# A change to a kernel

A Trainium2 kernel in raw Bass. Each change is traced through the code before it is run; then its result is given, and at the end why.

## The inputs

From the reference program:

~~~python
kernel_name = 'mk_sandwich_d1_jaxref_r8_13f8a5'
~~~

The reference program's inputs, by name, type and shape:

~~~text
L0_attn_dense: float32 [8, 512, 128]
L0_attn_adj_rows: int32 [16384]
L0_attn_adj_cols: int32 [16384]
L0_attn_adj_vals: float32 [16384]
L0_attn_wq: float32 [128, 32]
L0_attn_wk: float32 [128, 32]
L0_attn_wv_w: float32 [128, 128]
L0_attn_wv_b: float32 [128]
L0_attn_qkv_w: float32 [128, 1536]
L0_attn_out_w: float32 [512, 128]
L0_attn_out_b: float32 [128]
L0_attn_conv_w: float32 [8, 1, 33, 1]
L0_ffn_keys: float32 [16, 128]
L0_ffn_w1: float32 [16, 512, 128]
L0_ffn_b1: float32 [16, 512]
L0_ffn_w2: float32 [16, 128, 512]
L0_ffn_b2: float32 [16, 128]
L0_ffn_rw: float32 [16, 128]
L0_ffn_rb: float32 [16]
~~~

## The kernel

This version passes the check below. Parts that the changes do not touch are left out, as marked.

~~~python
import concourse.bass as bass
from concourse import mybir
from contextlib import ExitStack
def sandwich_kernel(nc, dense, adj_rows, adj_cols, adj_vals, wq, wk, wv_w, wv_b, qkv_w, wq_t, wk_t, out_w, out_b,
                    conv_pad, keys_t, w1_t, b1_t, w2_t, b2, rw_t, rb, out):
    fp32 = mybir.dt.float32
    bf16 = mybir.dt.bfloat16
    fp16 = mybir.dt.float16
    i32 = mybir.dt.int32
    ALU = mybir.AluOpType
    ACT = mybir.ActivationFunctionType
    AX = mybir.AxisListType
    P = 128
    B, N, D = dense.shape
# ... lines 15 to 28 left out
    EG = 8
# ... lines 30 to 33 left out
    E, TOPK = keys_t.shape[1], 4
    F = w1_t.shape[2]
    FC = F // P
    EPS = 1e-5
    S = 2
    TS = T // S
    JT = TS * TOPK
    NI = JT + E - 1
    JALL, IALL = S * JT, S * NI
    XW = D + 2 * E
# ... lines 44 to 48 left out
    XR = 24
    PACE = 12
    XSEM = 12
    WR = 4
# ... lines 53 to 57 left out
    with ctx:
# ... lines 59 to 107 left out
        EDGE_OC, EDGE_OR = EDGES // 2, EDGES // 2 + NT * EG * P
        WB = F + FC
        shared = sb("shared", [P, max(EDGE_OR + EG * N, E * (WB + FC * D))])
        colb = shared[:, 0:EDGE_OC].bitcast(fp16)
        oh_c = shared[:, EDGE_OC:EDGE_OR].bitcast(bf16).rearrange("p (a c n) -> p a c n", a=2, c=NT)
        oh_r = shared[:, EDGE_OR:EDGE_OR + EG * N].bitcast(bf16).rearrange("p (a j n) -> p a j n", a=2, j=EG)
        EDGE_OR1 = EDGE_OR + EG * N // 2
        qlT, klT = [shared[:, EDGE_OR1 + i * HP * B * L:EDGE_OR1 + (i + 1) * HP * B * L]
# ... lines 116 to 119 left out
        band_up = shared[:, EDGE_OC:EDGE_OC + H * WIN].rearrange("p (h m) -> p h m", h=H)
        outT = shared[:, EDGE_OR1:EDGE_OR1 + NT * N].rearrange("p (c n) -> p c n", c=NT)
        w2_sb = shared[:, E * WB:E * (WB + FC * D)].rearrange("p (e c d) -> p e c d", e=E, c=FC)
        BH = B // S
        XL = 2 * BH * D
        xl = [m[:, a:a + n * XL // 2].rearrange("p (a b d) -> p a b d", a=n, b=BH)
              for m, a, n in ((xnT, 0, 2), (shared, WR * WB, NT))]
        sg = [m[:, a:a + 2 * XL].rearrange("p (a b d) -> p a b d", a=NT, b=BH)
              for m, a in ((xnT, XL), (shared, WR * WB + 2 * XL))]
# ... lines 129 to 156 left out
        neg = sb("neg", [P, EC])
        vals = sb("vals", [P, EC])
        colT = sb("colT", [P, EC], fp16)
        col_dram = nc.dram_tensor("col_dram", [EDGES], fp16, kind="Internal").ap()
        kv, kvr = [xnT[:, i * N:(i + 1) * N].rearrange("p (a j q) -> p a j q", a=2, j=EG) for i in range(2)]
        kvs = xnT[:, 2 * N:2 * N + EG * NS * QK].bitcast(bf16).rearrange("p (a j n q) -> p a j n q", a=2, j=EG, n=NS)
        prod = xnT[:, 4 * N:4 * N + NT * NS * QK].rearrange("p (t n q) -> p t n q", t=NT, n=NS)
        row_away = xnT[:, 6 * N:7 * N].bitcast(fp16).rearrange("p (a n) -> p a n", n=N)
        arow = xnT[0:1, 5 * N:6 * N]
        asc = sb("asc", [1, 4])
        alpha = sb("alpha", [P, NT])
        nalpha = sb("nalpha", [P, NT])
        shift = sb("shift", [P, T])
        nmr = sb("nmr", [P, T])
        attf = att[:, :, :].rearrange("p a n -> p (a n)")
        taken = [0]
        def of_att(width):
            taken[0] += width
            return attf[:, taken[0] - width:taken[0]]
        logits, tmp_e, k0, k1, k2, k3, pos_e = [of_att(TE).rearrange("p (t e) -> p t e", t=TS) for _ in range(7)]
        chosen = pos_e
        after = attf[:, 0:JT * E // 2].bitcast(bf16).rearrange("p (j e) -> p j e", e=E)
        top8 = of_att(TS * 8).rearrange("p (t k) -> p t k", t=TS)
        topi = of_att(TS * 8).bitcast(mybir.dt.uint32).rearrange("p (t k) -> p t k", t=TS)
        chosen_b = of_att(TE // 2).bitcast(bf16).rearrange("p (t e) -> p t e", t=TS)
        pos, lane, tile_of, pos_i, lane_i = [of_att(TS * TOPK).rearrange("p (t k) -> p t k", t=TS) for _ in range(5)]
        pos_i, lane_i = pos_i.bitcast(i32), lane_i.bitcast(i32)
        start_e = of_att(E)
        thr_i, thr = of_att(E).bitcast(i32), of_att(E)
        YW = 2 * D
        yk_0 = attf[:, 0:3 * TOPK * YW].rearrange("p (a k n) -> p a k n", a=3, k=TOPK)
        gates = attf[:, 3 * TOPK * YW:3 * TOPK * YW + TE].rearrange("p (t e) -> p t e", t=TS)
        x2n = sb("x2n", [P, T])
        comb = sb("comb", [P, E])
        ksq = sb("ksq", [P, E])
        lbias = sb("lbias", [P, E])
        upper = sb("upper", [P, P], bf16)
        ones_b = sb("ones_b", [P, P], bf16)
        code = sb("code", [P, T])
        row_of = sb("row_of", [P, T])
        place = sb("place", [P, JT])
        ncode = sb("ncode", [P, T])
        iota_p = sb("iota_p", [P, 1])
        blk_cmp = sb("blk_cmp", [P, E])
        blk_exp = sb("blk_exp", [P, 1])
        exp_row = sb("exp_row", [1, 2 * P], i32)
        xd = [nc.dram_tensor(f"xd{h}", [P * TS, XW], fp32, kind="Internal").ap() for h in range(S)]
        yd = nc.dram_tensor("yd", [TOPK * P * T, D], fp32, kind="Internal").ap()
        xT_ring = xnT[:, 0:2 * N].rearrange("p (a n) -> p a n", a=2)
        xrow = xnT[:, 2 * N:2 * N + TS * XW].rearrange("p (t w) -> p t w", w=XW)
        tot, cum = [xnT[:, 7 * N + i * TE:7 * N + (i + 1) * TE].rearrange("p (e t) -> p e t", e=E) for i in range(2)]
        HOT = TOPK * P // 2
        hot_lane, hot_tile, away = [[
            m[:, a:a + n * k * w // 2].bitcast(fp16).rearrange("p (a k n) -> p a k n", a=n, k=k)
            for n, (m, a) in zip(ns, at)] for ns, k, w, at in (
                (HB, TOPK, P, ((early, 0), (xnT, 0))),
                ((TS, HB[1]), TOPK, JT, ((early, 3 * SLOTS * D // 2), (xnT, HB[1] * HOT))),
                (HB, 1, P, ((early, HB[0] * HOT), (xnT, 7 * N))))]
        khots = attf[:, 2 * TE:(2 + TOPK) * TE].rearrange("p (k t e) -> p k t e", k=TOPK, t=TS)
        khot_pos = xnT[:, 0:TOPK * TE].rearrange("p (k t e) -> p k t e", k=TOPK, t=TS)
        scaled = xnT[:, 2 * N:2 * N + TS * D].rearrange("p (t d) -> p t d", d=D)
        part_of = [early[:, 2 * N + k * TE:2 * N + (k + 1) * TE].rearrange("p (t e) -> p t e", t=TS) for k in range(TOPK)]
        xgT = early[:, 0:SLOTS * D].rearrange("p (a d) -> p a d", a=SLOTS)
        yg = early[:, SLOTS * D:2 * SLOTS * D].rearrange("p (a d) -> p a d", a=SLOTS)
        idx_src, idx_dst = [early[:, 2 * SLOTS * D + i * JALL:2 * SLOTS * D + (i + 1) * JALL].bitcast(mybir.dt.uint32)
                            for i in range(2)]
        valf = value[:, :, :].rearrange("p t d -> p (t d)")
        work = [0]
        def of_work(width):
# ... lines 226 to 232 stand in the diff
        w1_now = shared[:, 0:WR * WB].rearrange("p (a f) -> p a f", a=WR)
        w1b = nc.dram_tensor("w1b", [P, E, WB], fp32, kind="Internal").ap()
        mask = [attf[:, 3 * TOPK * YW - JT * E // 2:3 * TOPK * YW].bitcast(bf16).rearrange("p (j e) -> p j e", e=E),
                sb("mask_1", [P, JT, E], bf16)]
        gT = pinv_c[:, 2 * WB + JALL:2 * WB + JALL + TE].rearrange("p (q n) -> p q n", n=P)
        YCHUNKS = TS * D // YW
        yk = shared[:, 0:TOPK * TS * D].rearrange("p (k n) -> p k n", k=TOPK)
        YCUTS = [b * NT for b in range(BH + 1)]
        Y_PE = (1, 3)
        khot = [k0, k1, k2, k3]
        topf = idx_f[:, 0, :].rearrange("p (t k) -> p t k", t=T)
        gsum = p1m
        bank = [ctx.enter_context(nc.psum_tensor(f"bank{i}", [P, 512], fp32)) for i in range(8)]
        x_in = [sem(f"x_in{i}") for i in range(4)]
        wv_in, wqkv_in, wt_in, encw_in, band_in = [sem(s) for s in (
            "wv_in", "wqkv_in", "wt_in", "encw_in", "band_in")]
        edge_in, col_moved, ffnc_in = [sem(s) for s in ("edge_in", "col_moved", "ffnc_in")]
        w_in = sem("w_in")
        const_step, const_ready = sem("const_step"), sem("const_ready")
        dve_step, act_step = sem("dve_step"), sem("act_step")
        stat_ready, std_ready, xn_ready, xnT_ps, xnT_ready, val_ps, val_ready, xl_ready = [sem(s) for s in (
            "stat_ready", "std_ready", "xn_ready", "xnT_ps", "xnT_ready", "val_ps", "val_ready", "xl_ready")]
        xl_ps, ql_ps, ql_ready, kl_ps, kl_ready, v_ps, v_ready = [sem(s) for s in (
            "xl_ps", "ql_ps", "ql_ready", "kl_ps", "kl_ready", "v_ps", "v_ready")]
        a2_ps, row_shift, row_exp = [sem(s) for s in ("a2_ps", "row_shift", "row_exp")]
        r_ps, r1_ready, r3_ready, s3_ps, s3_max, p3_ready, p3T_ps, p3T_ready, a3v_ps, a3v_ready = [sem(s) for s in (
            "r_ps", "r1_ready", "r3_ready", "s3_ps", "s3_max", "p3_ready", "p3T_ps", "p3T_ready", "a3v_ps", "a3v_ready")]
        xnT_odd, p1_ready, p1T_ps, p1T_ready = [sem(s) for s in ("xnT_odd", "p1_ready", "p1T_ps", "p1T_ready")]
        xT_ready = sem("xT_ready")
        band_ps, band_ready = sem("band_ps"), sem("band_ready")
        xT_ps, max_ready, max_ps, ohr_act = [sem(s) for s in ("xT_ps", "max_ready", "max_ps", "ohr_act")]
        pz_ps, t_ready, pzT_ready, tz_ps, zn_ps, z_ready, zT_ready = [sem(s) for s in (
            "pz_ps", "t_ready", "pzT_ready", "tz_ps", "zn_ps", "z_ready", "zT_ready")]
        m_ps, m_ready, conv_ps, outT_ready, xg_ps, enc0_ready, enc_ready = [sem(s) for s in (
            "m_ps", "m_ready", "conv_ps", "outT_ready", "xg_ps", "enc0_ready", "enc_ready")]
        encT_k_q_ps, encT_ready, q_ready, ksp_ready = [sem(s) for s in (
            "encT_k_q_ps", "encT_ready", "q_ready", "ksp_ready")]
        colT_need, colT_ps, colT_ready = [sem(s) for s in ("colT_need", "colT_ps", "colT_ready")]
        ohc_ready, ohr_ready, kg_ps, kv_ready, kvu_ready, kvr_ready, kvs_ready, g_done = [sem(s) for s in (
            "ohc_ready", "ohr_ready", "kg_ps", "kv_ready", "kvu_ready", "kvr_ready", "kvs_ready",
            "g_done")]
        alpha_ps, arow_ready, aexp_ready = [sem(s) for s in ("alpha_ps", "arow_ready", "aexp_ready")]
        alpha_ready, gated_done, sw_ready, x2_ready, norm_ready, value_sum = [sem(s) for s in (
            "alpha_ready", "gated_done", "sw_ready", "x2_ready", "norm_ready", "value_sum")]
        comb_ready, ksq_ps, logit_ps, lshift, lexp = [sem(s) for s in (
            "comb_ready", "ksq_ps", "logit_ps", "lshift", "lexp")]
        xd_done, chosen_ready, prefix_ps, bexp_ready, bexp_ps, exp_ready = [sem(s) for s in (
            "xd_done", "chosen_ready", "prefix_ps", "bexp_ready", "bexp_ps", "exp_ready")]
        hot_ready, hot_used = sem("hot_ready"), sem("hot_used")
        sorted_ready, hot_lane_ready, idx_ready = [sem(s) for s in ("sorted_ready", "hot_lane_ready", "idx_ready")]
        gates_ready, yk_used = sem("gates_ready"), sem("yk_used")
        gT_ps, gT_ready, own_ready = sem("gT_ps"), sem("gT_ready"), sem("own_ready")
        xg_in, y_out = [[sem(f"{s}{i}") for i in range(n)] for s, n in (("xg_in", XSEM), ("y_out", RING))]
        xgT_ps, xgT_ready, up_ps, h_ready, down_ps, y_ready = [sem(s) for s in (
            "xgT_ps", "xgT_ready", "up_ps", "h_ready", "down_ps", "y_ready")]
        w1_in = [sem(f"w1_in{s}") for s in range(WR)]
        yk_in, pool_done = [sem(f"yk_in{i}") for i in range(3 + len(YCUTS) - 1)], sem("pool_done")
        out_ready, out_done = sem("out_ready"), sem("out_done")
        block = ctx.enter_context(nc.Block())
        def tok(t):
            return slice(t * P, (t + 1) * P)
        def loaded(b):
            return min(b, 2 + b // 4)
        def freed(eng, sem, count):
            if count > 0:
                eng.wait_ge(sem, count)
        def step_of(n):
            return n // JT * NI + n % JT
        def tile_at(i):
            return i // NI * JT + min(i % NI, JT - 1)
        def brought(i):
            if i < NI:
# ... lines 305 to 314 left out
        def expert(eng, i):
            at = i // NI * P + i % NI
            _, e = nc.values_load_multi_w_load_instructions(
                exp_row[0:1, at:at + 1], engines=[eng.engine], min_val=0, max_val=E - 1,
                skip_runtime_bounds_check_because="the row is clamped to 0..E-1 when it is made")
            return e[0]
        def slot_of(i, e):
            return (i // NI * JT + i % NI - e) & (SLOTS - 1)
# ... lines 323 to 338 left out
        def last_sum(t):
# ... lines 340 to 342 left out
            return bank[3 if t >= T - NT // 2 else Y_PE.index(c)][:, tok(t % NT)]
# ... lines 344 to 348 left out
        def _(sp):
# ... lines 350 to 354 left out
            sp.dma_start(band_up[:, :, :], bass.AP(tensor=conv_pad.tensor, offset=0,
# ... lines 356 to 371 left out
            sp.dma_start(w1b[:, :, 0:F], w1_t).then_inc(w_in, 16)
            sp.dma_start(w1b[:, :, F:WB], b1_t).then_inc(w_in, 16)
# ... lines 374 to 382 left out
            sp.dma_start(w2_sb, w2_t).then_inc(w_in, 16)
# ... lines 384 to 392 left out
            def first_weights(i):
                e = expert(sp, i)
                freed(sp, h_ready, i - WR + 1)
                sp.dma_start(w1_now[:, i % WR, :], w1b[:, bass.ds(e, 1), :].rearrange("p a f -> p (a f)"))\
                  .then_inc(w1_in[i % WR], 16)
            def finish(i):
                j = i - NI - 16
# ... lines 400 to 402 left out
                if 0 <= j < 3 * YCHUNKS and j % 3 == 0:
                    c = j // 3
                    freed(sp, yk_used, c - 2)
# ... lines 406 to 412 left out
            for i in range(IALL):
                if i == NI:
# ... lines 415 to 418 left out
                elif i >= NI:
# ... lines 420 to 428 left out
        def _(pool):
# ... lines 430 to 498 left out
            step(pool.tensor_tensor(out=xrow[:, :, D + E:XW], in0=part_of[1][:, :, :], in1=part_of[3][:, :, :], op=ALU.add))
# ... lines 500 to 506 left out
            def rows(n):
                if n >= PACE:
                    pool.wait_ge(xgT_ps, n - PACE + 1)
                if n >= XR:
                    pool.wait_ge(own_ready, 3 * ((n - XR) // GRP) + 1)
                if n >= XSEM:
                    pool.wait_ge(xg_in[n % XSEM], 16 * (n // XSEM))
                pool.indirect_dma_start(out=xg[:, n % XR, :], out_offset=None, in_=xd[n // JT][:, :],
                                        in_offset=bass.IndirectOffsetOnAxis(ap=idx_src[:, n:n + 1], axis=0))\
                    .then_inc(xg_in[n % XSEM], 16)
            def results(m):
# ... lines 518 to 520 left out
                pool.indirect_dma_start(out=yd[:, :],
                                        out_offset=bass.IndirectOffsetOnAxis(ap=idx_dst[:, m:m + 1], axis=0),
# ... lines 523 to 545 left out
        def _(act):
# ... lines 547 to 647 left out
            def row_distances(pair, s, used=True):
                if used:
                    act.wait_ge(ohr_act, 4 * pair + 2 * s)
                for a in range(EACT):
                    ins = act.activation(row_away[:, a, :], iota_r[:, :], ACT.Abs, scale=-1.0,
                                         bias=idx_f[:, 0, bass.ds((2 * pair + s) * EG + EG - EACT + a, 1)])
# ... lines 654 to 690 left out
                weights(1, t, sg[1][:, t, :, :])
            table(1, ACT.Sqrt)
            def part_std(h, n, quarter):
                act.wait_ge(stat_ready, B + n)
                act.activation(std[:, tiles(h)], mv[:, tiles(h), 1], ACT.Sqrt, bias=eps_c[:, quarter:quarter + 1])\
                   .then_inc(std_ready, 1)
            def x2T_copy(b):
                act.wait_ge(xnT_ps, B + b + 1)
                act.activation(xT_ring[:, b % 2, :], x2T_bank(b)[:, :], ACT.Copy).then_inc(xnT_ready, 1)
            def row(t, b):
                ins = act.activation(xrow[:, t % TS, 0:D], x[:, t, :], ACT.Identity, bias=nmr[:, t:t + 1],
                                     scale=rstd[:, t:t + 1])
                if t == b * NT + NT - 1:
                    ins.then_inc(xn_ready, 1)
            def gate_exp(h):
                act.wait_ge(lshift, h + 1)
                act.activation(gates[:, :, :], gates[:, :, :], ACT.Exp).then_inc(lexp, 1)
            def hot_lanes(t):
                h, s = t // TS, t % HB[t // TS]
                freed(act, hot_used, t - HB[h] + 1)
                step(act.activation(away[h][:, s, 0, :], iota_r[:, 0:P], ACT.Abs, scale=-1.0,
                                    bias=lane[:, t % TS, TOPK - 1:TOPK]))
                act.activation(hot_lane[h][:, s, TOPK - 1, :], away[h][:, s, 0, :], ACT.Relu,
                               bias=code[:, t:t + 1], scale=ncode[:, t:t + 1]).then_inc(hot_lane_ready, 1)
            def target_parts():
                act.wait_ge(chosen_ready, 1)
                for k in range(1, TOPK):
                    act.activation(part_of[k][:, :, :], khot[k][:, :, :], ACT.Copy, scale=float(k * P * T))\
                       .then_inc(lexp, 1)
            def gT_copy(h):
                act.wait_ge(gT_ps, 5 * h + 1)
                act.activation(gT[:, :, :].rearrange("p q n -> p (q n)"), bank[4][:, TE:2 * TE], ACT.Copy)\
                   .then_inc(gT_ready, 1)
            def bias_copy(q):
                h = q // 4
                act.wait_ge(gT_ps, 5 * h + q % 4 + 2)
                act.activation(xn[:, q * NT:(q + 1) * NT, :].rearrange("p t d -> p (t d)"), bias_bank(q)[:, :],
                               ACT.Copy).then_inc(gT_ready, 1)
            act.wait_ge(const_ready, 3)
            part_std(0, 1, 1)
            for b in range(BH):
                x2T_copy(b)
            part_std(0, 2, 0)
            act.wait_ge(norm_ready, B + 1)
            for t in range(TS):
                row(t, t // NT)
            gate_exp(0)
            target_parts()
            act.wait_ge(sorted_ready, 2)
            for t in range(LANES_ACT):
                hot_lanes(t)
            gT_copy(0)
            for q in range(BH):
                bias_copy(q)
            table(2, ACT.Gelu)
            def prepare(i):
                if i in (15, 17, 19, 21):
                    x2T_copy(BH + (i - 15) // 2)
                if i == 30:
                    gate_exp(1)
                elif i == HOT_STEP:
                    act.wait_ge(sorted_ready, 5)
                if hots_of(i):
                    hot_lanes(hots_of(i))
            def finish(i):
                j = i - NI
                if j == 2:
                    gT_copy(1)
                elif j in (5, 7, 9, 11):
# ... lines 760 to 768 stand in the diff
                act.wait_ge(xgT_ps, n + 1)
                if n >= SLOTS:
                    act.wait_ge(up_ps, step_of(n - SLOTS) + E)
                act.activation(xgT[:, n % SLOTS, :], bank[n % 2][:, 0:P], ACT.Copy).then_inc(xgT_ready, 1)
            act.wait_ge(xd_done, 16)
            for n in range(brought(0)):
                xT_copy(n)
            for i in range(IALL):
                gelu(i)
                for n in range(brought(i), brought(i + 1)):
                    xT_copy(n)
                if i < NI:
                    prepare(i)
                else:
                    finish(i)
            def last_std(c):
                act.wait_ge(stat_ready, B + 6 + c)
                act.activation(std[:, (BH + c) * NT:(BH + c + 1) * NT], mv[:, (BH + c) * NT:(BH + c + 1) * NT, 1],
                               ACT.Sqrt, bias=eps_c[:, 0:1]).then_inc(std_ready, 1)
            def last_norms(c):
                act.wait_ge(norm_ready, B + 4 + c)
                for t in range((BH + c) * NT if c < BH - 1 else T - NT // 2, (BH + c + 1) * NT):
                    ins = act.activation(xn[:, t, :], last_sum(t), ACT.Identity, bias=nmr[:, t:t + 1],
                                         scale=rstd[:, t:t + 1])
                ins.then_inc(value_sum, 1)
            table(1, ACT.Sqrt)
            for c in range(BH):
                last_std(c)
                last_norms(c)
        @block.vector
        def _(dve):
            steps = [0]
            v = nc.vector
            def step(ins):
                steps[0] += 1
                ins.then_inc(dve_step, 1)
                dve.wait_ge(dve_step, steps[0])
            def row_stats(src, t, last):
                for i in t:
                    ins = v.bn_stats(stats[:, i, :], src[:, i, :])
                step(ins)
                for i in t:
                    ins = v.bn_aggr(mv[:, i, :], stats[:, i, :])
                ins.then_inc(last, 1)
            def batch(b):
                return range(b * NT, (b + 1) * NT)
            def norm(sl):
                step(v.reciprocal(rstd[:, sl], std[:, sl]))
                return v.scalar_tensor_tensor(out=nmr[:, sl], in0=mv[:, sl, 0], scalar=-1.0, in1=rstd[:, sl],
                                              op0=ALU.mult, op1=ALU.mult)
            def batch_norm(b):
                dve.wait_ge(std_ready, b + 1)
                norm(slice(b * NT, (b + 1) * NT)).then_inc(norm_ready, 1)
            def values(b):
                if b == 0:
                    dve.wait_ge(wv_in, 32)
                dve.wait_ge(val_ps, b + 1)
                v.tensor_tensor(out=value[:, b * NT:(b + 1) * NT, :],
                                in0=bank[2 + b % 2][:, :].rearrange("p (t d) -> p t d", t=NT),
                                in1=wvb_row[:, :].unsqueeze(1).broadcast_to([P, NT, D]), op=ALU.add)\
                 .then_inc(val_ready, 1)
            dve.wait_ge(const_ready, 1)
            step(v.tensor_reduce(out=ident_c[:, :], in_=ident[:, :].rearrange("p (h j) -> p j h", j=L), axis=AX.X,
                                 op=ALU.add))
            for n, c in enumerate((7.0, 15.0)):
                ins = v.tensor_scalar(identw[:, n, :, :], ident_c[:, :].unsqueeze(1).broadcast_to([P, G2, L]), c, None,
                                      ALU.mult)
            ins.then_inc(xT_ready, 1)
            def stats_of(b):
# ... lines 838 to 1015 left out
            def one_hot_cols(pair, s):
                g = 2 * pair + s
                dve.wait_ge(kg_ps, 2 * pair + s + 1)
                for c in range(NT):
                    ins = v.tensor_scalar(oh_c[:, s, c, :], colb[:, bass.ds(g * (EG * P), EG * P)],
                                          iota_c[:, c:c + 1], None, ALU.is_equal)
                ins.then_inc(ohc_ready, 1)
            def one_hot_rows(pair, s):
                g = 2 * pair + s
                dve.wait_ge(g_done, 2 * pair + s + 1)
                for j in range(EG - EACT):
                    ins = v.tensor_scalar(oh_r[:, s, j, :], iota_r[:, :], idx_f[:, 0, bass.ds(g * EG + j, 1)], None,
                                          ALU.is_equal)
                ins.then_inc(ohr_ready, 1)
            def product(pair, s):
                g = 2 * pair + s
                dve.wait_ge(kg_ps, 2 * pair + s + 3)
                v.tensor_tensor(out=kv[:, s, :, :],
                                in0=bank[s][:, 0:EG * QK].rearrange("p (j q) -> p j q", j=EG),
                                in1=vals[:, bass.ds(g * EG, EG)].unsqueeze(2).broadcast_to([P, EG, QK]),
# ... lines 1036 to 1093 left out
            def some_stats(src, t0, t1, last):
# ... lines 1095 to 1099 left out
                if last:
# ... lines 1101 to 1186 left out
            def targets(h):
# ... lines 1188 to 1191 left out
                step(v.scalar_tensor_tensor(out=xrow[:, :, D + E:XW], in0=khot[3][:, :, :], scalar=float(3 * P * T),
# ... lines 1193 to 1256 left out
            def lane_hots(t):
                h, s = t // TS, t % HB[t // TS]
                freed(dve, hot_used, t - HB[h] + 1)
# ... lines 1260 to 1311 left out
            def normal(to, of, t, last):
                ins = v.tensor_scalar(to, of, rstd[:, t:t + 1], nmr[:, t:t + 1], ALU.mult, ALU.add)
                if t % NT == NT - 1:
                    ins.then_inc(last, 1)
# ... lines 1316 to 1381 left out
                elif i == LIST_STEP:
                    row_list(1)
                if hots_of(i):
                    tile_hots(hots_of(i), 1)
                    lane_hots(hots_of(i))
            def finish(i):
                j = i - NI - 18
                if 31 <= j < 31 + TS:
                    normal(xn[:, j - 31, :], xn[:, j - 31, :], j - 31, value_sum)
                if 0 <= j < 3 * YCHUNKS:
                    c = j // 3
                    two = xn[:, 2 * c:2 * c + 2, :]
                    if j % 3 < 2:
                        dve.wait_ge(*yk_at(0, c))
                        if c == 0 and j == 0:
                            dve.wait_ge(gT_ready, 5)
                        for k in (2 * (j % 3), 2 * (j % 3) + 1):
                            ins = v.tensor_tensor(out=two, in0=two, in1=yk_0[:, c % 3, k, :]
                                                  .rearrange("p (t d) -> p t d", d=D), op=ALU.add)
                            if k < TOPK - 1:
                                step(ins)
                        if j % 3 == 1:
                            ins.then_inc(yk_used, 1)
                            dve.wait_ge(yk_used, c + 1)
                    else:
                        some_stats(xn, 2 * c, 2 * c + 2, c == YCHUNKS - 1)
                elif 26 <= j <= 28:
                    root(0, j - 26, 5, EPS)
                elif j == 30:
                    norm_3(0)
                elif j >= 30 and (j - 36) % 4 == 0 and 0 <= (j - 36) // 4 < BH:
                    add_up((j - 36) // 4)
            def norm_3(h):
                sl = tiles(h)
                step(negative_mean(sl))
                v.tensor_tensor(out=nmr[:, sl], in0=nmr[:, sl], in1=shift[:, sl], op=ALU.subtract)\
                 .then_inc(norm_ready, 1)
                dve.wait_ge(norm_ready, B + 3 + h)
            def add_up(b):
                sl = slice(b * NT, (b + 1) * NT)
                dve.wait_ge(value_sum, b + 1)
                v.tensor_tensor(out=x[:, sl, :], in0=x[:, sl, :], in1=xn[:, sl, :], op=ALU.add)\
                 .then_inc(out_ready, 1)
            def bring(g):
                n, h = g * GRP, g * GRP // JT
                s, r, j = n % SLOTS, n % XR, n % JT
                dve.wait_ge(xgT_ps, n + GRP)
                v.tensor_tensor(out=own[:, s:s + GRP, :].rearrange("p j (a e) -> p j a e", a=2),
                                in0=xg[:, r:r + GRP, D:XW].rearrange("p j (a e) -> p j a e", a=2),
                                in1=mask[h][:, j:j + GRP, :].unsqueeze(2).broadcast_to([P, GRP, 2, E]),
                                op=ALU.mult).then_inc(own_ready, 1)
                if n >= SLOTS:
                    for m in range(n, n + GRP):
                        dve.wait_ge(y_out[m % RING], 16 * ((m - SLOTS) // RING + 1))
                v.memset(yg[:, s:s + GRP, :], 0.0).then_inc(own_ready, 1)
                dve.wait_ge(own_ready, 3 * g + 1)
                v.tensor_reduce(out=idx_dst[:, n:n + GRP], in_=own[:, s:s + GRP, E:2 * E], axis=AX.X, op=ALU.max)\
                 .then_inc(own_ready, 1)
            def y_add(i, e):
                at = slot_of(i, e)
                dve.wait_ge(down_ps, i + 1)
                dve.wait_ge(own_ready, 3 * (tile_at(i) // GRP + 1))
                freed(dve, y_ready, i)
                y = yg[:, bass.ds(at, 1), :].rearrange("p a d -> p (a d)")
                v.scalar_tensor_tensor(out=y, in0=bank[6 + i % 2][:, 0:P],
                                       scalar=own_f[:, bass.ds(at * (2 * E) + e, 1)],
                                       in1=y, op0=ALU.mult, op1=ALU.add).then_inc(y_ready, 1)
            dve.wait_ge(xd_done, 16)
            dve.wait_ge(exp_ready, 1)
# ... lines 1451 to 1468 stand in the diff
                for k in range(TOPK):
                    step(v.tensor_tensor(out=xn[:, TS + t0:TS + t1, :], in0=xn[:, TS + t0:TS + t1, :],
                                         in1=yk[:, k, t0 * D:t1 * D].rearrange("p (t d) -> p t d", d=D), op=ALU.add))
            def last_stats(c):
                for t in batch(BH + c):
                    ins = v.bn_stats(stats[:, t, :], last_sum(t))
                step(ins)
                for t in batch(BH + c):
                    ins = v.bn_aggr(mv[:, t, :], stats[:, t, :])
                ins.then_inc(stat_ready, 1)
            def last_shift(c):
                sl = slice((BH + c) * NT, (BH + c + 1) * NT)
                dve.wait_ge(std_ready, B + 3 + c)
                step(norm(sl))
                v.tensor_tensor(out=nmr[:, sl], in0=nmr[:, sl], in1=shift[:, sl], op=ALU.subtract)\
                 .then_inc(norm_ready, 1)
            dve.wait_ge(gT_ready, 10)
            last_adds(0, 0, NT)
            last_stats(0)
            last_adds(2, 2 * NT, 3 * NT)
            last_shift(0)
            dve.wait_ge(val_ps, B + 1)
            last_stats(1)
            last_stats(2)
            last_shift(1)
            add_up(BH)
            last_shift(2)
            dve.wait_ge(val_ps, B + 3)
            last_stats(3)
            add_up(BH + 1)
            last_shift(3)
            dve.wait_ge(norm_ready, B + 4 + 3)
            for t in range(T - NT, T - NT // 2):
                ins = v.tensor_scalar(xn[:, t, :], last_sum(t), rstd[:, t:t + 1], nmr[:, t:t + 1], ALU.mult, ALU.add)
            step(ins)
            add_up(BH + 2)
            add_up(BH + 3)
        @block.tensor
        def _(pe):
            mm = nc.tensor.matmul
            def transposes(dst, src, n, width=P):
                for t in range(n):
                    ins = nc.tensor.transpose(dst(t), src(t), ident[:, :])
                return ins
            def idle(n, at):
                for _ in range(n):
                    mm(bank[at][:, :], zeros[:, 0:P], zeros[:, :], start=True, stop=True)
            pe.wait_ge(const_ready, 1)
            def band_product(c):
                w = BAND_CUTS[c]
                pe.wait_ge(band_in, 16)
                if c < 2:
                    pe.wait_ge(val_ready, B - 1 + c)
                else:
                    pe.wait_ge(band_ready, 1)
                mm(bank[2 + c % 2][:, 0:w], flip[:, :], band_up[:, :, :].rearrange("p h m -> p (h m)")[:, c * N:c * N + w],
                   start=True, stop=True).then_inc(band_ps, 1)
            def value_product(b):
                if b == 0:
                    pe.wait_ge(wv_in, 32)
                pe.wait_ge(*xnT_of(b))
                if b >= 2:
                    pe.wait_ge(val_ready, b - 1)
                for t in range(NT):
                    ins = mm(bank[2 + b % 2][:, tok(t)], xnT[:, tok(b * NT + t)], wv_sb[:, :], start=True, stop=True)
                ins.then_inc(val_ps, 1)
            for b in range(B):
                pe.wait_ge(xn_ready, b + 1)
                if b >= 2:
                    pe.wait_ge(*xnT_of(b - 2))
                transposes(lambda t: bank[b % 2][:, tok(t)], lambda t: xn[:, b * NT + t, :], NT).then_inc(xnT_ps, 1)
# ... lines 1540 to 1546 left out
            def v_product(t):
# ... lines 1548 to 1551 left out
                mm(bank[3 - t % 2][:, :], xnT[:, tok(t)], wqkv_sb[:, 2 * H * DH:3 * H * DH], start=True, stop=True)\
# ... lines 1553 to 1624 left out
            def s1(half):
                for t in (2 * half, 2 * half + 1):
                    ins = mm(bank[6 + half][:, (t % 2) * 256:(t % 2) * 256 + H * L], xnT[:, tok(t)], r1[:, :],
                             start=True, stop=True)
                ins.then_inc(a2_ps, 1)
            def p3_T(g):
                pe.wait_ge(outT_ready, g + 1)
                transposes(lambda t: bank[4 + g][:, tok(t)], lambda t: p3[:, g, tok(t)], NT).then_inc(p3T_ps, 1)
            def p1_T(g):
# ... lines 1634 to 1638 left out
                transposes(lambda t: bank[5 - g][:, tok(t)],
# ... lines 1640 to 1651 left out
            def conv_out(t):
# ... lines 1653 to 1655 left out
                for c in range(HP):
                    ins = mm(bank[6][:, tok(t)], outT[:, c, tok(t)], outw_sb[:, c, :], start=(t == 0 and c == 0),
# ... lines 1658 to 1725 left out
            for t in range(NT):
                for g in range(G2):
                    ins = mm(bank[6][:, tok(t)], p1T[:, g, tok(t)], mw[:, g, :], start=False, stop=(g == G2 - 1),
# ... lines 1729 to 1731 left out
            transposes(lambda t: bank[1][:, tok(t)], lambda t: xn[:, t, :], NT).then_inc(encT_k_q_ps, 1)
            pe.wait_ge(encT_ready, 1)
            for t in range(NT):
                ins = mm(bank[3][:, t * QK:(t + 1) * QK], encT[:, tok(t)], wk_sb[:, :], start=True, stop=True)
            ins.then_inc(encT_k_q_ps, 1)
            for t in range(NT):
                ins = mm(bank[2][:, t * QK:(t + 1) * QK], encT[:, tok(t)], wq_sb[:, :], start=True, stop=True)
# ... lines 1739 to 1753 left out
            def segment(pair, s):
# ... lines 1755 to 1757 left out
                for j in range(EG):
                    for c in range(NT):
                        ins = mm(bank[4][:, c * NS * QK:(c + 1) * NS * QK], oh_r[:, s, j, tok(c)],
# ... lines 1761 to 1776 left out
            for t in range(NT):
                ins = mm(bank[5][0:1, tok(t)], araw[:, t:t + 1], ident[:, :], start=True, stop=True)
# ... lines 1779 to 1781 left out
            for t in range(NT):
                ins = mm(bank[6][:, t:t + 1], arow[0:1, tok(t)], ones[0:1, 0:1], start=True, stop=True)
# ... lines 1784 to 1787 left out
            def x2_T(b):
# ... lines 1789 to 1791 left out
                transposes(lambda t: x2T_bank(b)[:, tok(t)], lambda t: x[:, b * NT + t, :], NT).then_inc(xnT_ps, 1)
            def router(b):
# ... lines 1794 to 1796 left out
                for t in range(NT):
                    at = (b % BH * NT + t) * E
                    ins = mm(bank[4][:, at:at + E], xT_ring[:, b % 2, tok(t)], comb[:, :], start=True, stop=True)
# ... lines 1800 to 1805 left out
                mm(bank[5][:, TE:2 * TE], ones_b[:, :], flat, start=True, stop=True).then_inc(prefix_ps, 1)
            def table(t):
                h, s = t // TS, t % HB[t // TS]
                if act_lane(t):
                    pe.wait_ge(hot_lane_ready, act_lanes(t))
                pe.wait_ge(hot_ready, t + 1 + t // NT + 1 if h == 0 else TS + TS // NT + 2 * (t - TS + 1))
                for k in range(TOPK):
                    ins = mm(bank[5][:, 0:JT], hot_lane[h][:, s, k, :], hot_tile[h][:, hot_slot(t), k, :],
                             start=(t % TS == 0 and k == 0), stop=(t % TS == TS - 1 and k == TOPK - 1))
                ins.then_inc(hot_used, 1)
            def step_experts(h):
                pe.wait_ge(bexp_ready, h + 1)
                mm(bank[7 - 3 * h][0:1, 0:P], blk_exp[:, 0:1], ident[:, :], start=True, stop=True).then_inc(bexp_ps, 1)
            def gates_T(h):
                pe.wait_ge(gates_ready, 2 * h + 2)
                transposes(lambda q: bank[4][:, TE + q * P:TE + (q + 1) * P],
                           lambda q: gates[:, q * BT:(q + 1) * BT, :].rearrange("p t e -> p (t e)"), TS // BT)\
                    .then_inc(gT_ps, 1)
            def bias_rows(q):
                pe.wait_ge(gT_ready, max(q, 1) if q < 4 else q + 2)
                mm(bias_bank(q)[:, :], gT[:, q % 4 // 2, :], b2_bd[:, (q % 2) * 512:(q % 2 + 1) * 512],
                   start=True, stop=True).then_inc(gT_ps, 1)
            pe.wait_ge(stat_ready, B + 1)
            idle(10, 7)
            for b in range(BH):
                x2_T(b)
                if b >= 1:
                    router(b - 1)
            router(BH - 1)
            pe.wait_ge(const_ready, 3)
            prefix(0)
            for t in range(TS):
                table(t)
            step_experts(0)
            gates_T(0)
            for q in range(BH):
                bias_rows(q)
            def prepare(i):
                if i in (14, 16, 18, 20):
                    b = BH + (i - 14) // 2
                    x2_T(b)
                    if b > BH:
                        router(b - 1)
                elif i == 22:
                    router(B - 1)
                elif i == 35:
                    prefix(1)
                elif i == HOT_STEP + 16:
                    step_experts(1)
                if hots_of(i - 1):
                    table(hots_of(i - 1))
            def finish(i):
                j = i - NI
                if j == 1:
                    gates_T(1)
                elif j in (4, 6, 8, 10):
                    bias_rows(4 + (j - 4) // 2)
            def rows_T(n):
                pe.wait_ge(xg_in[n % XSEM], 16 * (n // XSEM + 1))
                freed(pe, xgT_ready, n - 1)
                nc.tensor.transpose(bank[n % 2][:, 0:P], xg[:, n % XR, 0:D], ident[:, :]).then_inc(xgT_ps, 1)
            def up(i, e):
                pe.wait_ge(xgT_ready, tile_at(i) + 1)
                pe.wait_ge(w1_in[i % WR], 16 * (i // WR + 1))
                freed(pe, h_ready, i - 1)
                x_now = xgT[:, bass.ds(slot_of(i, e), 1), :].rearrange("p a d -> p (a d)")
                for c in range(FC):
                    ins = mm(bank[2 + i % 2][:, tok(c)], w1_now[:, i % WR, tok(c)], x_now, start=True, stop=True)
                ins.then_inc(up_ps, 1)
            def down(i, e):
# ... lines 1876 to 1882 stand in the diff
            pe.wait_ge(w_in, 48)
# ... lines 1884 to 1892 stand in the diff
                if i + 1 < IALL:
# ... lines 1894 to 1905 stand in the diff
                some = bank[3 if t1 == TS else Y_PE.index(c)][:, at:at + (t1 - t0) * P]
                mm(some, ident[:, :], xn[:, TS + t0:TS + t1, :].rearrange("p t d -> p (t d)"), start=True, stop=False)
                pe.wait_ge(*yk_at(1, c))
                for k in range(TOPK):
                    ins = mm(some, ident[:, :], yk[:, k, t0 * D:t1 * D], start=False, stop=(k == TOPK - 1))
                ins.then_inc(val_ps, 1)
            idle(34, 2)
            pe.wait_ge(*yk_at(1, 0))
            idle(8, 2)
            pe.wait_ge(gT_ready, 10)
            last_sums(1, NT, 2 * NT)
            last_sums(3, 3 * NT, 3 * NT + NT // 2)
            last_sums(3, 3 * NT + NT // 2, TS)
def kernel(**inputs):
    import numpy as np
    import concourse.bacc as bacc
    from concourse.bass_utils import run_bass_kernel_spmd
    a = {k.split("_", 2)[2]: np.asarray(v) for k, v in inputs.items()}
    E, F, D = a["w1"].shape
    P, DH = 128, 64
    H = a["qkv_w"].shape[1] // (3 * DH)
    taps = a["conv_w"].reshape(H, -1)
    K = taps.shape[1]
    conv_pad = np.zeros((H, 2 * P - 2 + K), taps.dtype)
    conv_pad[:, P - 1:P - 1 + K] = taps[:, ::-1]
    def heads(w):
        return w.reshape(D, H, DH).transpose(2, 1, 0)
    arrays = dict(
        dense=a["dense"], adj_rows=a["adj_rows"], adj_cols=a["adj_cols"], adj_vals=a["adj_vals"], wq=a["wq"],
        wk=a["wk"], wv_w=a["wv_w"], wv_b=a["wv_b"], qkv_w=a["qkv_w"], wq_t=heads(a["qkv_w"][:, :H * DH]),
        wk_t=heads(a["qkv_w"][:, H * DH:2 * H * DH]), out_w=a["out_w"], out_b=a["out_b"], conv_pad=conv_pad,
        keys_t=a["keys"].T, w1_t=a["w1"].transpose(2, 0, 1), b1_t=a["b1"].reshape(E, F // P, P).transpose(2, 0, 1),
        w2_t=a["w2"].reshape(E, D, F // P, P).transpose(3, 0, 2, 1), b2=a["b2"], rw_t=a["rw"].T, rb=a["rb"])
    arrays = {k: np.ascontiguousarray(v) for k, v in arrays.items()}
    nc = bacc.Bacc("TRN2", target_bir_lowering=False, num_devices=1)
    args = {k: nc.dram_tensor(f"in_{k}", v.shape, mybir.dt.from_np(v.dtype), kind="ExternalInput").ap()
            for k, v in arrays.items()}
    args["out"] = nc.dram_tensor("out_x", a["dense"].shape, mybir.dt.float32, kind="ExternalOutput").ap()
    sandwich_kernel(nc, **args)
    r = run_bass_kernel_spmd(nc, [{f"in_{k}": v for k, v in arrays.items()}], core_ids=[0])
    return r.results[0]["out_x"]
~~~

## The check

Each version is built for the chip and then run in the instruction-level simulator with its race detector on. The run must end, and the outputs must be finite and agree with the reference within bounds. A version can fail by a data race, a semaphore race, a deadlock, NaN or inf, wrong values, a read of memory that it has not written, or a refusal by the build. The simulator fills memory that was never written with NaN and refuses most reads of bytes that still belong to an earlier tile. The race detector takes semaphore waits and drains, with what follows from them, as order. Queue order serves between TensorE's matmuls and transposes, except in the row-tile case below; on another engine it does not order a compute instruction's write after an earlier compute instruction's read, whatever the distance. It also counts as data races, when nothing orders them, two engines on one PSUM bank and 32-partition quadrant, reads included; two matmuls from different row tiles of one tiling mode into one bank and quadrant; and two Pool instructions in which different Q7 cores both read or both write the same 16 partitions, the cores being counted from each operand's start partition. A wait on an engine's compute instruction covers its earlier compute instructions. Most reads of SBUF or PSUM bytes last written under another tensor's name are refused, padding included.

## Change 1, to the kernel above

~~~diff
--- before.py
+++ after.py
@@ -226,7 +226,8 @@
             work[0] += width
             return valf[:, work[0] - width:work[0]]
         xg = shared[:, WR * WB:WR * WB + XR * XW].rearrange("p (a d) -> p a d", a=XR)
-        hT = of_work(2 * F).rearrange("p (a f) -> p a f", a=2)
+        HR = 3
+        hT = shared[:, WR * WB:WR * WB + HR * F].rearrange("p (a f) -> p a f", a=HR)
         own_f = of_work(SLOTS * 2 * E)
         own = own_f.rearrange("p (a n) -> p a n", a=SLOTS)
         zero_r = attf[:, 3 * TOPK * YW + TE:3 * TOPK * YW + 2 * TE]
@@ -760,9 +761,9 @@
                     bias_copy(4 + (j - 5) // 2)
             def gelu(i):
                 act.wait_ge(up_ps, i + 1)
-                freed(act, down_ps, i - 1)
+                freed(act, down_ps, i - HR + 1)
                 for c in range(FC):
-                    ins = act.activation(hT[:, i % 2, tok(c)], bank[2 + i % 2][:, tok(c)], ACT.Gelu,
+                    ins = act.activation(hT[:, i % HR, tok(c)], bank[2 + i % 2][:, tok(c)], ACT.Gelu,
                                          bias=w1_now[:, i % WR, F + c:F + c + 1])
                 ins.then_inc(h_ready, 1)
             def xT_copy(n):
@@ -1451,18 +1452,18 @@
             for g in range(brought(0) // GRP):
                 bring(g)
             for i in range(IALL):
-                if i - 2 == NI:
+                if i - 3 == NI:
                     dve.wait_ge(exp_ready, 2)
-                e = expert(dve, i - 2) if i >= 2 else None
+                e = expert(dve, i - 3) if i >= 3 else None
                 for g in range(brought(i) // GRP, brought(i + 1) // GRP):
                     bring(g)
-                if i >= 2:
-                    y_add(i - 2, e)
+                if i >= 3:
+                    y_add(i - 3, e)
                 if i < NI:
                     prepare(i)
                 else:
                     finish(i)
-            for i in (IALL - 2, IALL - 1):
+            for i in range(IALL - 3, IALL):
                 y_add(i, expert(dve, i))
             def last_adds(c, t0, t1):
                 dve.wait_ge(*yk_at(1, c))
@@ -1876,7 +1877,7 @@
                 pe.wait_ge(h_ready, i + 1)
                 freed(pe, y_ready, i - 1)
                 for c in range(FC):
-                    ins = mm(bank[6 + i % 2][:, 0:D], hT[:, i % 2, tok(c)], w2_sb[:, bass.ds(e, 1), c, :]
+                    ins = mm(bank[6 + i % 2][:, 0:D], hT[:, i % HR, tok(c)], w2_sb[:, bass.ds(e, 1), c, :]
                              .rearrange("p a d -> p (a d)"), start=(c == 0), stop=(c == FC - 1))
                 ins.then_inc(down_ps, 1)
             pe.wait_ge(exp_ready, 1)
@@ -1884,9 +1885,9 @@
             for n in range(brought(0)):
                 rows_T(n)
             pe.wait_ge(gT_ready, 5)
-            before, e, after_e = None, None, expert(pe, 0)
+            before, last, e, after_e = None, None, None, expert(pe, 0)
             for i in range(IALL):
-                before, e = e, after_e
+                before, last, e = last, e, after_e
                 up(i, e)
                 if i + 1 == NI:
                     pe.wait_ge(exp_ready, 2)
@@ -1894,12 +1895,13 @@
                     after_e = expert(pe, i + 1)
                 for n in range(brought(i), brought(i + 1)):
                     rows_T(n)
-                if i >= 1:
-                    down(i - 1, before)
+                if i >= 2:
+                    down(i - 2, before)
                 if i < NI:
                     prepare(i)
                 else:
                     finish(i)
+            down(IALL - 2, last)
             down(IALL - 1, e)
             def last_sums(c, t0, t1):
                 at = t0 % NT * P
~~~

### Trace

1. The diff, hunk by hunk.
 - Allocation: `HR = 3`. `hT` leaves the `value` work area (`of_work(2 * F)`) for `shared[:, WR * WB:WR * WB + HR * F]`. The later `of_work` pieces shift down by 2F.
 - `gelu`: the wait becomes `down_ps >= i - HR + 1` and the slot `i % HR`. Banks 2 and 3 stay as the source.
 - DVE loop: `y_add` runs three steps behind, the `exp_ready` wait moves to `i - 3 == NI`, and the tail handles the last three.
 - `down`: reads `hT[:, i % HR, ...]`.
 - PE loop: keeps `before, last, e`, runs `down(i - 2, before)`, and adds `down(IALL - 2, last)` as a tail.

2. Expert values on PE. Before the loop `e` is None and `after_e` is e0.
 - Trip 0: before None, last None, e = e0.
 - Trip 1: last = e0, e = e1.
 - Trip 2: before = e0, and `down(0, before)` gets the right expert.
 - Last trip: last = e of IALL-2 and e = e of IALL-1. The trip runs `down(IALL - 3, before)`, and the two tail calls finish the list. Each step is run once, with its own expert.

3. Does the three-slot ring of `hT` hold by itself?
 - `gelu(3)` writes slot 0 and waits `freed(act, down_ps, 1)`, so `down(0)`, the reader of slot 0, is complete.
 - `gelu(10)` writes slot 1 and waits `down_ps >= 8`, so `down(7)`, the last reader of slot 1, is complete.
 - `down(i)` waits `h_ready >= i + 1`, so the write comes before the read. Within `hT` alone the ring is sound.

4. Do banks 2/3 and 6/7 keep their order?
 - `up(i)` still waits `freed(pe, h_ready, i - 1)`, so `gelu(i - 2)` has read bank 2 + i % 2.
 - `down(i)` waits `freed(pe, y_ready, i - 1)`, so `y_add(i - 2)` has read bank 6 + i % 2. Both pairs close.

5. Can the deeper lag close a cycle among PE, ACT and DVE?
 - In PE trip i, `down(i - 2)` needs `h_ready >= i - 1`, which is `gelu(i - 2)`, and `y_ready >= i - 3`, which is `y_add(i - 4)` from DVE trip i - 1.
 - `y_add(i - 4)` needs `down_ps >= i - 3`, which is `down(i - 4)` from PE trip i - 2.
 - `gelu(i)` needs `down_ps >= i - 2`, which is `down(i - 3)` from PE trip i - 1. These all point backwards.
 - One of the paths that remain: `bring(g)` waits `y_out` for tile m - SLOTS, whose result follows its last `y_add`. The values of SLOTS and RING, the body of `brought` and the body of `results` are left out, so the slack there cannot be counted. No verdict rests on it.

6. DVE expert reads. At trip NI + 3 the wait `exp_ready >= 2` precedes `expert(dve, NI)`, the first read of half 1. The tail `range(IALL - 3, IALL)` covers three steps after the loop ended at `y_add(IALL - 4)`. The counts are complete.

7. Who else owns the new bytes of `hT`?
 - The context line directly above is `xg = shared[:, WR * WB:WR * WB + XR * XW]`, with XR = 24. The new line is `hT = shared[:, WR * WB:WR * WB + HR * F]`.
 - Both start at column WR * WB. Row 0 of `xg` covers columns 0 to XW - 1 past that point, and `hT[:, 0, :]` covers 0 to F - 1.
 - `F = FC * P` with FC at least 1, so F is at least 128. XW = D + 2E. D is 128, since `rows_T` transposes `xg[:, n % XR, 0:D]` into `bank[n % 2][:, 0:P]` and other lines use D and P alike.
 - Even at FC = 1 the first slot of `hT` covers the D columns of `xg` row 0, and the three slots (at least 384 columns) cover its `D:XW` tail and part of row 1. Both views exist during the same loop.

8. Are the first accesses ordered?
 - `gelu(0)` waits `up_ps >= 1`. PE issues `rows_T(n)` for all of `brought(0)` before `up(0)`, and a wait on a PE instruction covers earlier ones, so those transposes have read their rows.
 - DVE is different. `bring(0)` reads `xg[:, r:r + GRP, D:XW]` in the `own` multiply after `xgT_ps >= GRP`, and signals `own_ready`.
 - `gelu(i)` waits only `up_ps` and `down_ps`. For i = 0, 1 and 2 the `down_ps` count is not positive. Neither `up` nor `rows_T` waits on `own_ready`.
 - Up to three `gelu` writes, reaching column 3F, can therefore run before DVE finishes `bring(0)`. `y_add(0)`, which waits on `own_ready`, is first required through `y_ready >= 1` by `down(2)`. The DVE read of row 0's tail against these ACT writes has no ordering chain.

9. Do later trips restore an order?
 - Pool refills row 0 with n = 24. `rows(24)` waits `xgT_ps >= 13`, `own_ready >= 3 * 0 + 1` and `xg_in[0] >= 32`. None concerns `h_ready` or `down_ps`.
 - The indirect DMA writes `xg[:, 0, :]` while ACT rewrites `hT[:, 0, :]` in later steps (i = 6, 9, 12 and so on), and PE reads it in `down`. No wait ties a given `gelu` or `down` to that DMA, it seems.
 - `xgT_ps >= 13` says only that thirteen rows were transposed. PE transposes rows ahead of the steps that use them, so `hT` stays in use while the DMA runs.
 - In the other direction, `gelu` has no wait on `xg_in`, so it may overwrite row 0 after the DMA lands and before `rows_T(24)` reads it. The Trainium skill's DMA page gives a kernel author only completion semaphores as ordering, and none is waited on here by ACT.
 - `rows_T(24)` could then transpose gelu output in place of token data, giving wrong numbers as well.

10. Would another failure come earlier? Both views carry the tensor name `shared`, so the rule about bytes under another name does not refuse the access. Every read has a writer. The new operand is an SBUF fp32 slice, legal as ACT output and as the PE stationary operand. The move adds no allocation, because the slice lies within `shared`: 3F against the 24 rows of `xg`. A space refusal does not arise from it.

11. Ranking. The overlap of `hT` and `xg` is certain from the two printed lines. It first shows as unordered accesses to the same SBUF bytes: ACT `gelu` against the DVE `bring` read, then Pool's row DMA against `gelu` and `down`. Wrong values follow from the same overlap, but the race detector should report first. The unseen slack around `bring` is only a possibility and ranks lower. The forecast is a data race in `shared`.

Verdict before the run: it fails with a data race (chance of passing: 3 in 100).

### Result

The version failed with a data race.

~~~text
RaceCondition: Single-core race (core 0)
WRITE(shared) without proper synchronization with prior op READ(shared) which is PE instruction #2804, but this WRITE is only synchronized with PE instructions through #2803.
Prior Instruction I-12620 :  PE Matmult wait:S[xgT_ready]>=1 out=[dt.float32@bank0_set:[[512, 128], [1, 128]]] in=[dt.float32@ident_set:[[128, 128], [1, 128]], dt.float32@shared_set+2384:[[16448, 128], [1, 128]]] start_tensor_calc=True stop_tensor_calc=True is_transpose=True tile_size=(128, 128) tile_position=(0, 0)  update:S[xgT_ps]++1
Current Instruction I-3400 : ACT Activation out=[dt.float32@shared_set+2320:[[16448, 128], [1, 128]]] in=[dt.float32@bank2_set+256:[[512, 128], [1, 128]], dt.float32@shared_set+514:[[16448, 128], [1, 1]], 1, 0] func=ActivationFunctionType.Gelu 
~~~

## Trying a fix

Step 7 found the overlap. With F = 512 and WR * WB = 2064, `gelu(0)` writes `hT` columns 2320 to 2447; PE #2804 transposes `xg` row 2 from 2384. The write is synchronized only through #2803. A repair needs three slots outside live rows, below `w2_sb`.

~~~diff
--- before.py
+++ after.py
@@ -228,5 +228,5 @@
         xg = shared[:, WR * WB:WR * WB + XR * XW].rearrange("p (a d) -> p a d", a=XR)
         HR = 3
-        hT = shared[:, WR * WB:WR * WB + HR * F].rearrange("p (a f) -> p a f", a=HR)
+        hT = shared[:, E * WB - HR * F:E * WB].rearrange("p (a f) -> p a f", a=HR)
         own_f = of_work(SLOTS * 2 * E)
         own = own_f.rearrange("p (a n) -> p a n", a=SLOTS)
~~~

With E = 16 and XW = 160, `xg` ends at column 5904, the printed `sg[1]` ends at 6160, and `w2_sb` starts at 8256. The three slots take 6720 to 8255. The final `yk` overlaps them, but its rows need the last results, which likely follow every `down`. The risks are a left-out view in this gap and the uncounted slack of `results` with the deeper lag. A pass is more likely than not. Chance of passing: 73 in 100.

The patched version passed the check.

The run confirms that the overlap of `hT` and `xg` was the fault and that the deeper lag builds and ends in the simulator; the patched version was not run on a chip. The patch cures the fault, adds no wait and keeps every part of the change. "A repair needs three slots [...] below `w2_sb`" is too narrow: any SBUF bytes free during the loop would do, if their uses before and after it are ordered against `gelu` and `down`. The forecast guessed at left-out lines for other views in the gap, for `yk` and for `results`. The columns 2320 to 2447 are columns of `shared` and only the third of four writes of `gelu(0)`; together the four cover 2064 to 2575.

## Why change 1 failed

The check decides the case: two engines' accesses to the same SBUF bytes, at least one of them a write, need an order that follows from semaphore waits or drains. Of PE's own instructions, a wait on a PE instruction covers only that one and earlier ones, and row 2 is transposed after `up(0)`, outside what step 8 cleared. Before the change, `hT` lay in the `value` work area, apart from `xg`, so no such wait was needed.

A chip could give wrong values too: engines run unsynchronized, so `gelu(0)` can overwrite row 2 before it is transposed (not run).

The trace in hindsight. The forecast was right. Step 7, the shared base of `hT` and `xg`, decided it.

Step 7 is false in "part of row 1": with XW = 160, 384 columns cover rows 0 and 1 and 64 columns of row 2; the real three slots are 1536 columns.

Step 8 is false in "Up to three `gelu` writes": `gelu(3)` and `gelu(4)` need only `down(0)` and `down(1)`, so five can precede `down(2)`.

Step 9 is false in "says only that thirteen rows were transposed": `rows_T(12)` waits `xgT_ready >= 11`, and ACT runs `xT_copy(10)` after `gelu(0)`, so the count also orders `gelu(0)` before that DMA; it need not bind every later `gelu` write. For the same reason step 9's "No wait ties a given `gelu` or `down` to that DMA" is false for `gelu(0)`, and it is false for `down(0)` too, which PE issues before `rows_T(12)`.

Step 11 is false in "It first shows as": the reported pair is ACT against the PE transpose of row 2, outside the rows step 8 cleared.

Step 5 left slack on left-out lines; the patched version, with the same lag, passes, which settles that deadlock doubt for the simulator.

To carry over. When a buffer is moved into a slice of a shared tensor, work out its column range against every view live in the same loop, and for each overlap look for an order over every conflicting read and write, those issued after the producer's signal included.
